# A change to a kernel

A Trainium2 kernel in Tile for eight cores. Each change is traced through the code before it is run; then its result is given, and at the end why.

## The inputs

From the reference program:

~~~python
kernel_name = 'mk_adj_preln_d4_adj_r2_f5057c'
~~~

The reference program's inputs, by name, type and shape, before any split over the cores:

~~~text
x: bfloat16 [4096, 128]
adj: bfloat16 [4096, 4096]
L0_gnn_W: bfloat16 [128, 256]
L0_gnn_b: bfloat16 [128]
L1_gnn_W: bfloat16 [128, 128]
L1_gnn_b: bfloat16 [128]
L2_gnn_W_msg: bfloat16 [128, 128]
L2_gnn_b_msg: bfloat16 [128]
L2_gnn_W_ih: bfloat16 [384, 128]
L2_gnn_W_hh: bfloat16 [384, 128]
L2_gnn_b_ih: bfloat16 [384]
L2_gnn_b_hh: bfloat16 [384]
L3_gnn_W1: bfloat16 [128, 128]
L3_gnn_b1: bfloat16 [128]
L3_gnn_W2: bfloat16 [128, 128]
L3_gnn_b2: bfloat16 [128]
~~~

## The kernel

This version passes the check below. Parts that the changes do not touch are left out, as marked.

~~~python
from contextlib import ExitStack, nullcontext
import concourse.bass as bass
from concourse import mybir
from concourse.masks import make_identity
F32 = mybir.dt.float32
BF16 = mybir.dt.bfloat16
FP16 = mybir.dt.float16
U16 = mybir.dt.uint16
U32 = mybir.dt.uint32
ALU = mybir.AluOpType
ACT = mybir.ActivationFunctionType
AX = mybir.AxisListType
# ... lines 13 to 18 left out
def kernel(tc, ins, outs):
    nc = tc.nc
    out = outs[0]
    P = 128
    V, S, G, T = nc.vector, nc.scalar, nc.gpsimd, nc.tensor
# ... lines 24 to 30 left out
    with ExitStack() as es:
        es.enter_context(order)
        manual(E.PE)
        keep = es.enter_context(tc.sbuf_pool(name="keep", bufs=1))
        work = es.enter_context(tc.sbuf_pool(name="work", bufs=2))
        tiny = es.enter_context(tc.sbuf_pool(name="tiny", bufs=6))
# ... lines 37 to 47 left out
        row = lambda n: ins[n].rearrange("(o d) -> o d", o=1)
        col = lambda n: ins[n].rearrange("(d o) -> d o", o=1)
        def load_adj(r, cs=slice(0, 4)):
            return nc.sync.dma_start(out=adj_nat[r][:, cs, :], in_=adj_v[:, cs, r * 512 : (r + 1) * 512])
# ... lines 52 to 54 left out
        b0r = load("b0r", [1, P], row("L0_gnn_b"), nc.scalar)
        ones = keep.tile([P, P], BF16, name="ones")
        V.memset(ones[:], 1.0)
        eps5 = keep.tile([P, 1], F32, name="eps5")
        V.memset(eps5[:], 1e-5)
        eps10 = keep.tile([P, 1], F32, name="eps10")
        V.memset(eps10[:], 1e-10)
        scr = keep.tile([P, 2], F32, name="scr")
        S.activation(out=scr[:, :1], in_=eps5[:], func=ACT.Abs_reciprocal_sqrt)
        mhp = keep.tile([P, 4], F32, name="mhp")
        V.memset(mhp[:], -0.5)
# ... lines 66 to 72 left out
        V.tensor_copy(out=c32e[:], in_=c32[:96, :])
# ... lines 74 to 80 left out
        def rsqrt_act(dst, v, bias=0.0):
            S.activation(out=dst, in_=v, func=ACT.Abs_reciprocal_sqrt, bias=bias)
        def layer_norm(x, dst, extra=None, pool=False):
            n = len(x)
            st = tiny.tile([P, 4, 6], F32, name="st")
            mv = tiny.tile([P, 4, 2], F32, name="mv")
            for c in range(n):
                V.bn_stats(out=st[:, c, :], in_=x[c])
                V.bn_aggr(out=mv[:, c, :], in_=st[:, c, :])
            rs = tiny.tile([P, 4], F32, name="rs")
            if pool:
                ve = tiny.tile([P, 4], F32, name="ve")
                V.tensor_scalar_add(out=ve[:, :n], in0=mv[:, :n, 1], scalar1=1e-5)
                G.tensor_tensor(out=rs[:, :n], in0=ve[:, :n], in1=mhp[:, :n], op=ALU.pow)
            else:
                rsqrt_act(rs[:, :n], mv[:, :n, 1], eps5[:])
            xm = work.tile([P, 4, P], F32, name="xm", tag="xm")
            for c in range(n):
                V.tensor_scalar(out=xm[:, c, :], in0=x[c], scalar1=mv[:, c, 0:1], scalar2=0.0, op0=ALU.subtract, op1=ALU.max)
            last = None
            for c in range(n):
                if extra is None:
                    last = V.tensor_scalar(out=dst[c], in0=xm[:, c, :], scalar1=rs[:, c : c + 1], scalar2=None, op0=ALU.mult)
                else:
                    last = V.tensor_scalar(out=dst[c], in0=xm[:, c, :], scalar1=rs[:, c : c + 1], scalar2=extra[:, c : c + 1], op0=ALU.mult, op1=ALU.mult)
            return last, rs
        def ln_stats(x):
            n = len(x)
            st = tiny.tile([P, 4, 6], F32, name="st")
            mv = tiny.tile([P, 4, 2], F32, name="mv")
            for c in range(n):
                V.bn_stats(out=st[:, c, :], in_=x[c])
            for c in range(n):
                V.bn_aggr(out=mv[:, c, :], in_=st[:, c, :])
            rs = tiny.tile([P, 4], F32, name="rs")
            rsqrt_act(rs[:, :n], mv[:, :n, 1], eps5[:])
            xm = work.tile([P, 4, P], F32, name="xm", tag="xm")
            for c in range(n):
                V.tensor_scalar(out=xm[:, c, :], in0=x[c], scalar1=mv[:, c, 0:1], scalar2=0.0, op0=ALU.subtract, op1=ALU.max)
            return rs, xm
        def ln_out(stats, dst, extra=None):
            rs, xm = stats
            for c in range(len(dst)):
                if extra is None:
                    last = V.tensor_scalar(out=dst[c], in0=xm[:, c, :], scalar1=rs[:, c : c + 1], scalar2=None, op0=ALU.mult)
                else:
                    last = V.tensor_scalar(out=dst[c], in0=xm[:, c, :], scalar1=rs[:, c : c + 1], scalar2=extra[:, c : c + 1], op0=ALU.mult, op1=ALU.mult)
            return last
# ... lines 129 to 138 left out
        G.iota(shifts[:], [[1, 7]], base=5, channel_multiplier=0, allow_small_or_imprecise_dtypes=True)
        prow = keep.tile([P, 4], U32, name="prow")
        G.iota(prow[:], [[0, 4]], base=0, channel_multiplier=32, allow_small_or_imprecise_dtypes=True)
        bitm = keep.tile([P, 7], U32, name="bitm")
        G.memset(bitm[:], 1)
        m05 = keep.tile([P, 1], F32, name="m05")
        G.memset(m05[:], -0.5)
# ... lines 146 to 149 left out
        def bit_codes(dst, src):
            b = tiny.tile([P, 4, 7], U32, name="bits", bufs=2)
            V.tensor_tensor(out=b[:], in0=src.unsqueeze(2).to_broadcast([P, 4, 7]), in1=shifts[:].unsqueeze(1).to_broadcast([P, 4, 7]), op=ALU.logical_shift_right)
            V.tensor_scalar(out=b[:], in0=b[:], scalar1=1, scalar2=None, op0=ALU.bitwise_and)
            V.tensor_scalar(out=dst, in0=b[:], scalar1=2.0, scalar2=-1.0, op0=ALU.mult, op1=ALU.add)
        code32 = keep.tile([P, 32], F32, name="code32")
        G.iota(code32[:], [[1, 32]], base=0, channel_multiplier=0, allow_small_or_imprecise_dtypes=True)
        def agg_mm(ps, h, src, r, t, start, stop):
            T.matmul(ps[:], lhsT=src, rhs=adjT[r][:, t, h * 256 : (h + 1) * 256], start=start, stop=stop)
        def evac_T(ps, name):
            sb = work.tile([P, 256], BF16, name=name)
            S.copy(out=sb[:], in_=ps[:, :256])
            return sb
        waits = {}
        def send_half(cc, h, hall, src):
            with tc.issue_after(waits[id(cc)].ins) if h else nullcontext():
                incs = []
                for c in (2 * h, 2 * h + 1):
                    incs.append(cc.remote_dma_broadcast_einops(hall[:, c], src[:, c, :], remote_sem=cc.sems[c], repeat="R p d -> S p R d"))
                for c in (2 * h, 2 * h + 1):
                    waits[id(cc)] = cc.wait_inc(cc.sems[c], incs[c % 2], acquire=[hall[:, c]])
        def send_chunk(cc, c, hall, src):
            return cc.remote_dma_broadcast_einops(hall[:, c], src[:, c, :], remote_sem=cc.sems[c], repeat="R p d -> S p R d")
        def wait_chunks(cc, h, hall, incs):
            for i in range(2):
                waits[id(cc)] = cc.wait_inc(cc.sems[2 * h + i], incs[i], acquire=[hall[:, 2 * h + i]])
# ... lines 176 to 182 left out
        dd = keep.tile([P, 4], F32, name="dd")
# ... lines 184 to 188 left out
        with tc.psum_pool(name="psF", bufs=1, reuse_waits="tile") as psF:
# ... lines 190 to 212 left out
            def AG(r, ts=(0, 1, 2, 3), cs=range(4)):
                for c in cs:
# ... lines 215 to 221 left out
            def bcast_row(t, rw):
                pb = psF.tile([P, P], F32, name="pb", tag="o", bufs=3)
                mm = T.matmul(pb[:], lhsT=ones[:1, :], rhs=rw[:], start=True, stop=True)
                tc.add_manual_dep(mm.ins, ag_last.ins.name, NOSYNC, reason="aggregation first")
                S.copy(out=t[:], in_=pb[:])
            def own_part(h):
                T.matmul(aggs[h][:, :, :P], lhsT=ones[:1, :], rhs=b0r[:].unsqueeze(1).to_broadcast([1, 2, P]), start=True, stop=True)
# ... lines 229 to 231 left out
            for i in range(24):
                pt = psF.tile([P, 512], F32, name="ptx", tag="ptb", bufs=3) if i % 8 == 0 else pt
                T.matmul(pt[:, :P], lhsT=ones[:], rhs=ones[:], start=True, stop=True)
            transF(S.copy, w0T[:], [w0n[:, :P], w0n[:, P:]])
            for i in range(10):
                pt = psF.tile([P, 512], F32, name="ptx", tag="ptb", bufs=3) if i == 0 else pt
                T.matmul(pt[:, :P], lhsT=ones[:], rhs=ones[:], start=True, stop=True)
# ... lines 239 to 245 left out
            TR(0, (0,))
            project(0)
            transF(V.tensor_copy, h0T[:, 256:], [h0[:, c, :] for c in range(2, 4)])
            TR(0, (1,))
            hW_last = project(1)
            with tc.collective(replica_groups=GROUPS, shared_outs=[t[:] for t in h_all0], sems=2) as cc:
                inc = [cc.remote_dma_broadcast_einops(h_all0[h][:], hW[:, 2 * h : 2 * h + 2, :], remote_sem=cc.sems[h], repeat="R p c d -> S p R c d") for h in range(2)]
                for h in range(2):
                    cc.wait_inc(cc.sems[h], inc[h], acquire=[h_all0[h][:]])
            def after_h0(d):
                tc.add_manual_dep(d.ins, hW_last.ins.name, SYNC, reason="first exchange first")
            for r in range(3, 7):
                after_h0(load_adj(r))
            after_h0(load_adj(7, slice(0, 2)))
            after_h0(load_adj(7, slice(2, 4)))
            def load_late(name, shape, src):
                t = keep.tile(shape, BF16, name=name)
                after_h0(nc.sync.dma_start(out=t[:], in_=src))
                return t
            b1r = load_late("b1r", [1, P], row("L1_gnn_b"))
            w1n = load_late("w1n", [P, P], ins["L1_gnn_W"][:, :])
            wmn = load_late("wmn", [P, P], ins["L2_gnn_W_msg"][:, :])
            wih = load_late("wih", [P, 3, P], ins["L2_gnn_W_ih"].rearrange("(g o) d -> o g d", g=3))
            whh = load_late("whh", [P, 3, P], ins["L2_gnn_W_hh"].rearrange("(g o) d -> o g d", g=3))
            bmc_bf = load_late("bmc_bf", [P, 1], col("L2_gnn_b_msg"))
            after_h0(nc.sync.dma_start(out=brow[0:1, 0:384], in_=row("L2_gnn_b_ih")))
            after_h0(nc.sync.dma_start(out=brow[1:2, 0:256], in_=row("L2_gnn_b_hh")[:, 0:256]))
# ... lines 273 to 279 stand in the diff
                for j in range(4):
                    it = G.iota(lo[:, j, :, :, 0], [[1, 8], [32, 128]], base=8 * j, channel_multiplier=0, allow_small_or_imprecise_dtypes=True)
                    if i or j > 1:
                        after_h0(it)
            after_h0(G.memset(X_all[:], 0.0))
            TR(1)
            own_part(0); own_part(1)
            TR(2)
            for r in range(3):
                AG(r, (0, 1))
            AG(0, (2, 3)); AG(1, (2, 3)); TR(3); AG(2, (2, 3)); TR(4); AG(3); TR(5); AG(4); TR(6); AG(5)
            TR_half(7, 0); TR_half(7, 1)
            for h in range(2):
                AG(6, cs=(2 * h, 2 * h + 1)); ag_last = AG(7, cs=(2 * h, 2 * h + 1))
            manual(E.PE, E.DVE, E.Activation)
            def upd0(h):
                hs = slice(2 * h, 2 * h + 2)
                V.scalar_tensor_tensor(out=x1[:, hs, :], in0=aggs[h][:, :, :P], scalar=0.0, in1=x_bf[:, hs, :], op0=ALU.max, op1=ALU.add)
            with tc.collective(replica_groups=GROUPS, shared_outs=[hA1[:, c] for c in range(4)], sems=4) as cc:
                def deg(h):
                    rsqrt_act(dinv[:, 2 * h : 2 * h + 2], aggs[h][:, :, P], one1[:])
                    return S.copy(out=rsum[:, 2 * h : 2 * h + 2], in_=aggs[h][:, :, P])
                def upd0c(c):
                    V.scalar_tensor_tensor(out=x1[:, c, :], in0=aggs[0][:, c, :P], scalar=0.0, in1=x_bf[:, c, :], op0=ALU.max, op1=ALU.add)
                upd0c(0)
                deg(0)
                ln = ln_stats([x1[:, 0, :]])
                upd0c(1)
                ln_out(ln, [g1[:, 0, :]], dinv[:, 0:1])
                incs = [send_chunk(cc, 0, hA1, g1)]
# ... lines 310 to 321 left out
                incs.append(send_chunk(cc, 1, hA1, g1))
                wait_chunks(cc, 0, hA1, incs)
# ... lines 324 to 327 left out
                send_half(cc, 1, hA1, g1)
            rsqrt_act(dd[:], rsum[:])
            V.tensor_mul(out=sqrs[:], in0=rsum[:], in1=dd[:])
        with tc.psum_pool(name="psum", bufs=2, reuse_waits="tile") as psum:
            def trans(dst, srcs, eng=V):
                pt = psum.tile([P, 1024], BF16, name="pt", tag="o")
                for i, s in enumerate(srcs):
                    T.transpose(pt[:, i * P : (i + 1) * P], s, ident[:])
                (V.tensor_copy if eng is V else S.copy)(out=dst, in_=pt[:, : len(srcs) * P])
            def aggregate(h_all, extra=None, hooks={}, post_jA=None, post_jAB=None):
                ps = [psum.tile([P, 256], F32, name=f"agg{h}", tag="agg") for h in range(2)]
                for t in range(2):
                    for h in range(2):
                        for r in range(8):
                            agg_mm(ps[h], h, h_all[:, t, r, :], r, t, r == 0 and t == 0, False)
                        if t == 1 and (post_jA, post_jAB)[h] is not None:
                            (post_jA, post_jAB)[h]()
                for h in range(2):
                    n = 0
                    for t in range(2):
                        for r in range(8):
                            last = r == 7 and t == 1
                            if last and extra is not None:
                                extra(ps[h], h)
                            if h == 1 and n in hooks:
                                hooks[n](ps)
                            agg_mm(ps[h], h, h_all[:, 2 + t, r, :], r, 2 + t, False, last)
                            n += 1
                return ps
            def keep_warm(n, tag="o"):
                ws = psum.tile([P, 512], F32, name="ws", tag=tag)
                for i in range(n):
# ... lines 360 to 366 stand in the diff
            def side_work():
                with tc.issue_after(l0_last.ins):
                    cnat = tiny.tile([P, 4, 7], BF16, name="cnat", bufs=1)
                    bit_codes(cnat[:], prow[:])
                    V.tensor_tensor(out=bitm[:], in0=bitm[:], in1=shifts[:], op=ALU.logical_shift_left)
# ... lines 372 to 378 stand in the diff
                    dg = keep.tile([P, P], BF16, name=f"dg{c}")
                    V.tensor_copy(out=dg[:], in_=dgf[:])
                    dgl = keep.tile([P, P], BF16, name=f"dgl{c}")
                    V.tensor_sub(out=dgl[:], in0=dgf[:], in1=dg[:])
                    dgs.append((dg, dgl))
            def side_work2():
                ptc = psum.tile([28, 4, P], BF16, name="ptc", tag="o")
                for k in range(4):
                    T.transpose(ptc[:, k, :], codes0[:, k, :], ident[:])
                S.copy(out=ctab[:28], in_=ptc[:])
            def own_rows(ps, h):
                for i in range(2):
                    T.matmul(ps[:, i * P : (i + 1) * P], lhsT=g1[:, 2 * h + i, :], rhs=ident[:], start=False, stop=True, skip_group_check=True)
            aTl = {}
            o1 = {}
            def evacA(ps):
                aTl[0] = evac_T(ps[0], "aT")
            def dense1(h):
                o = psum.tile([P, 2, P], F32, name="o")
                for i in range(2):
                    T.matmul(o[:, i, :], lhsT=aTl[h][:, i * P : (i + 1) * P], rhs=w1mT[:, :P], start=True, stop=True)
                o1[h] = o
            agg1 = aggregate(hA1, own_rows, hooks={0: evacA, 4: lambda ps: dense1(0)}, post_jA=side_work)
            h2T = keep.tile([P, 512], BF16, name="h2T")
            def h2_trans(h):
                trans(h2T[:, h * 256 : (h + 1) * 256], [h2[:, 2 * h + i, :] for i in range(2)])
            x2 = keep.tile([P, 4, P], F32, name="x2")
# ... lines 406 to 408 left out
            def hh_mm(h):
                hhs[h] = work.tile([P, 2, P], F32, name="hh")
                for i in range(2):
                    c = 2 * h + i
                    V.scalar_tensor_tensor(out=hhs[h][:, i, :], in0=o1[h][:, i, :], scalar=dinv[:, c : c + 1], in1=b1b[:], op0=ALU.mult, op1=ALU.add)
            sst = {}
            def norm_in(h):
                sqs = work.tile([P, P], F32, name="sqs")
                ss = tiny.tile([P, 2], F32, name="ss")
                for i in range(2):
                    S.activation(out=sqs[:], in_=hhs[h][:, i, :], func=ACT.Square, accum_out=ss[:, i : i + 1])
                sst[h] = ss
            def norm_rs(h, i, n):
                ssc = tiny.tile([P, 2], F32, name="ssc")
                V.tensor_scalar_max(out=ssc[:, :n], in0=sst[h][:, i : i + n], scalar1=1e-24)
                rn = tiny.tile([P, 2], F32, name="rn")
                rsqrt_act(rn[:, :n], ssc[:, :n])
                return rn
            def norm_x(c, rn, i):
                V.scalar_tensor_tensor(out=x2[:, c, :], in0=hhs[c // 2][:, c % 2, :], scalar=rn[:, i : i + 1], in1=x1[:, c, :], op0=ALU.mult, op1=ALU.add)
            gates = []
            def gate_bias(h):
                grz = psum.tile([P, 2, 2, P], F32, name="grz", tag="grz")
                gn = psum.tile([P, 2, 2, P], F32, name="gn", tag="gn")
                brz = brow[:, 0:256].rearrange("k (g d) -> k g d", g=2).unsqueeze(2).to_broadcast([2, 2, 2, P])
                bn = brow[:, 256:512].rearrange("k (g d) -> k g d", g=2).unsqueeze(2).to_broadcast([2, 2, 2, P])
                T.matmul(grz[:], lhsT=ones[:2, :], rhs=brz, start=True, stop=True)
                T.matmul(gn[:], lhsT=ones[:2, :], rhs=bn, start=True, stop=True)
                gates.append((grz, gn))
# ... lines 438 to 444 left out
            with tc.collective(replica_groups=GROUPS, shared_outs=[hA2[:, c] for c in range(4)], sems=4) as cc:
# ... lines 446 to 449 left out
                aTl[1] = evac_T(agg1[1], "aT")
# ... lines 451 to 453 left out
                keep_warm(2, "agg")
# ... lines 455 to 457 left out
                incs = [send_chunk(cc, 0, hA2, h2)]
                lb = ln_stats([x2[:, 1, :]])
                ln_out(lb, [h2[:, 1, :]])
                incs.append(send_chunk(cc, 1, hA2, h2))
                wait_chunks(cc, 0, hA2, incs)
# ... lines 463 to 470 left out
                send_half(cc, 1, hA2, h2)
            S.activation(out=scr[:, 0:1], in_=rsl[:, 0:1], func=ACT.Sigmoid)
            dbc = keep.tile([P, 512], F32, name="dbc")
            def dbc_mm():
                for h in range(2):
                    dbp = psum.tile([P, 256], F32, name="dbp", tag="o")
                    for i in range(2):
                        dg, dgl = dgs[2 * h + i]
                        T.matmul(dbp[:, i * P : (i + 1) * P], lhsT=ones[:], rhs=dg[:], start=True, stop=False)
                        T.matmul(dbp[:, i * P : (i + 1) * P], lhsT=ones[:], rhs=dgl[:], start=False, stop=True)
                    S.copy(out=dbc[:, h * 256 : (h + 1) * 256], in_=dbp[:])
            msg = {}
            def msg_mm(h):
                mT = psum.tile([P, 256], F32, name="mT", tag="o")
                T.matmul(mT[:], lhsT=w1mT[:, P:], rhs=aTl[h][:], start=True, stop=True)
                msgT = work.tile([P, 256], BF16, name="msgT")
                S.activation(out=msgT[:], in_=mT[:], func=ACT.Relu, bias=bmc[:])
                msg[h] = msgT
            def gate_mm(h):
                grz, gn = gates[h]
                for i in range(2):
                    T.matmul(grz[:, :, i, :], lhsT=msg[h][:, i * P : (i + 1) * P], rhs=wgT[:, 0:256], start=False, stop=True, skip_group_check=True)
                for i in range(2):
                    T.matmul(gn[:, 0, i, :], lhsT=msg[h][:, i * P : (i + 1) * P], rhs=wgT[:, 256:384], start=False, stop=True, skip_group_check=True)
            rg, zg, zn, nn, u1 = {}, {}, {}, {}, {}
            def gru_gates(h):
                grz = gates[h][0]
                rg[h] = work.tile([P, 2, P], F32, name="rg")
                S.activation(out=rg[h][:], in_=grz[:, 0], func=ACT.Sigmoid)
                zg[h] = work.tile([P, 2, P], F32, name="zg")
                S.activation(out=zg[h][:], in_=grz[:, 1], func=ACT.Sigmoid)
                zn[h] = work.tile([P, 2, P], F32, name="zn")
                S.activation(out=zn[h][:], in_=grz[:, 1], func=ACT.Sigmoid, scale=-1.0)
                nn[h] = work.tile([P, 2, P], F32, name="nn")
                u1[h] = work.tile([P, 2, P], F32, name="u1")
            def gru_t(h):
                V.tensor_tensor(out=rg[h][:], in0=rg[h][:], in1=gates[h][1][:, 1], op=ALU.mult)
            def gru_t2(h):
                V.tensor_tensor(out=rg[h][:], in0=rg[h][:], in1=gates[h][1][:, 0], op=ALU.add)
            def gru_n(h):
                return S.activation(out=nn[h][:], in_=rg[h][:], func=ACT.Tanh)
            def gru_u(h, eng):
                hs = slice(2 * h, 2 * h + 2)
# ... lines 514 to 544 stand in the diff
            gW = late.tile([P, 4, P], BF16, name="gW")
            y_all = [late.tile([P, 8, 2, P], BF16, name=f"y_all{h}") for h in range(2)]
            hG = [t[:].rearrange("p r c d -> p (r c d)").rearrange("p (c r d) -> p c r d", c=2, r=8) for t in y_all]
            gTs, gWp = {}, {}
            def gw_T(h):
                gt = psum.tile([P, 256], BF16, name="gt", tag="gn")
                for i in range(2):
                    T.transpose(gt[:, i * P : (i + 1) * P], g3[:, 2 * h + i, :], ident[:])
                gTs[h] = gt
            def gw_Tc(h):
                t = work.tile([P, 256], BF16, name="aT")
                S.copy(out=t[:], in_=gTs[h][:])
                gTs[h] = t
            def gw_mm(h):
                gWp[h] = psum.tile([P, 256], F32, name="gwp", tag="gn")
                for i in range(2):
                    T.matmul(gWp[h][:, i * P : (i + 1) * P], lhsT=gTs[h][:, i * P : (i + 1) * P], rhs=w32[:], start=True, stop=True)
            def gw_out(h):
                S.copy(out=gW[:, 2 * h : 2 * h + 2, :], in_=gWp[h][:].rearrange("p (c d) -> p c d", c=2))
            def gw_tx(cc, h, k):
                return [cc.remote_dma_broadcast_einops(hG[h][:, c % 2], gW[:, c, :], remote_sem=cc.sems[k + c % 2], repeat="R p d -> S p R d") for c in (2 * h, 2 * h + 1)]
            def gw_wt(cc, h, k, incs):
                for i in range(2):
                    cc.wait_inc(cc.sems[k + i], incs[i], acquire=[hG[h][:, i]])
            tab = dram.tile([4096, P], BF16, name="tab")
            tab_v = tab[:].rearrange("(p c r) d -> p c r d", p=P, c=4)
            def tab_out(h):
                d = nc.sync.dma_start(out=tab_v[:, 2 * h : 2 * h + 2], in_=hG[h])
                if h:
                    for e in dup_d:
                        tc.add_manual_dep(d.ins, e.ins.name, NOSYNC, reason="small copies first")
            x3 = keep.tile([P, 4, P], F32, name="x3")
            g3 = keep.tile([P, 4, P], BF16, name="g3")
            hA3 = gathered("hA3")
            def gates_A(ps):
                gate_mm(0)
                gru_gates(0)
            def late_A(ps):
                h2_trans(1)
            def late_B(ps):
                gate_h(1)
            def first_A(ps):
                evacA(ps)
                h2_trans(0)
            def msg_A(ps):
                msg_mm(0)
                gate_h(0)
            agg2 = aggregate(hA2, hooks={0: first_A, 4: msg_A, 9: gates_A, 10: late_A, 14: late_B})
            with tc.collective(replica_groups=GROUPS, shared_outs=[hA3[:, c] for c in range(4)] + [hG[0][:, 0], hG[0][:, 1]], sems=6) as cc:
                gru_u(0, G)
                gru_t(0)
                gru_t2(0)
                gru_n(0)
                aTl[1] = work.tile([P, 256], BF16, name="aT")
                S.copy(out=aTl[1][:], in_=agg2[1][:])
# ... lines 600 to 625 stand in the diff
                    gwi = gw_tx(cc, 0, 4)
                    gw_wt(cc, 0, 4, gwi)
            tab_out(0)
            zT = keep.tile([P, 2, 256], BF16, name="zT")
# ... lines 630 to 648 stand in the diff
            def own_z(c):
                return zT[:].rearrange("p h d -> p (h d)")[:, c * P : (c + 1) * P]
            def half_z(pd, c, j, k, first=True):
                T.matmul(pd, lhsT=own_z(c), rhs=z_all[:, j, 4 * k : 4 * k + 4, :], start=first, stop=not first)
            def half_x(pd, j, k):
                rows = 64 if j >= 2 and k else 96
                T.matmul(pd, lhsT=c32e[:rows], rhs=X_all[:rows, j, 4 * k : 4 * k + 4, :], start=False, stop=True)
            def half_x2(pd, j, k, first):
                rows = slice(64 * k, 64 * k + 64)
                T.matmul(pd, lhsT=c32[rows, :], rhs=X_all[rows, j, 4 * k : 4 * k + 4, :], start=first, stop=not first)
            def dup_x(j):
                dup_d.append(nc.sync.dma_start(out=X_all[64:97, j, 4:8, :], in_=X_all[0:33, j, 4:8, :]))
            def key_hi(c, j):
                return keys[c % 2][:, j, :].bitcast(FP16).rearrange("p (n two) -> p n two", two=2)[:, :, 1]
            def key_out(dst, pd, c):
                S.activation(out=dst, in_=pd, func=ACT.Identity, scale=2.0, bias=nsq[:, c : c + 1])
            def key_max(c, j):
                V.max(out=top2[:, c, 8 * j : 8 * j + 8], in_=keys[c % 2][:, j, :])
            def sq_mm(h):
                sp = psum.tile([33, 256], F32, name="sp", tag="o")
                T.matmul(sp[:], lhsT=mhalf[:], rhs=zsqs[h][:], start=True, stop=True)
                sps[h] = sp
            def sq_a(h):
                V.tensor_copy(out=X[:, h, :], in_=sps[h][:])
            def sq_b(h):
                V.tensor_sub(out=X[32:33, h, :], in0=sps[h][32:33, :], in1=X[32:33, h, :])
            sqcs = {}
            def own_sq_mm(h):
                sqcs[h] = psum.tile([P, 2], F32, name="sqc", tag="o" if h else "agg")
                for i in range(2):
                    T.matmul(sqcs[h][:, i : i + 1], lhsT=zsqs[h][:, i * P : (i + 1) * P], rhs=mhalf[:, :1], start=True, stop=True)
            def own_sq(h):
                V.tensor_scalar(out=nsq[:, 2 * h : 2 * h + 2], in0=sqcs[h][:], scalar1=2.0 * SQ_SCALE, scalar2=-KEY_SHIFT, op0=ALU.mult, op1=ALU.add)
            with tc.collective(replica_groups=GROUPS, shared_outs=[z_all[:, c] for c in range(4)] + [X_all[:33, c] for c in range(4)] + [hG[1][:, 0], hG[1][:, 1]], sems=10) as cc:
                def tx(dst, src, h, k):
                    zi = src[:].rearrange("p h (c d) -> p (h c) d", c=2)
                    return [cc.remote_dma_broadcast_einops(dst[: src.shape[0], c], zi[:, c], remote_sem=cc.sems[k + c], repeat="R p d -> S p R d") for c in (2 * h, 2 * h + 1)]
                def wt(dst, h, k, incs):
# ... lines 687 to 695 stand in the diff
                z_evac(agg3, 1)
                sq_mm(0)
                z_mm(1)
                gw_T(1)
                sq_a(0)
                own_sq_mm(0)
                sq_b(0)
                gw_Tc(1)
                gw_mm(1)
                z_out(1)
                gw_out(1)
                own_sq(0)
                early = [[psum.tile([P, 512], F32, name="pd0", tag=t) for t in ("grz", "gn")] for u in range(2)]
                def early_z(u):
                    for k in range(2):
                        half_z(early[u][k][:], 0, u, k)
                def early_x(u):
                    for k in range(2):
                        half_x(early[u][k][:], u, k)
                        key_out(key_hi(0, u)[:, k * 512 : (k + 1) * 512], early[u][k][:], 0)
                early_z(0)
                with tc.issue_after(w.ins):
# ... lines 718 to 725 stand in the diff
                    i3 = tx(X_all, X, 1, 4)
                    w = wt(z_all, 1, 0, i1)
                    w = wt(X_all, 1, 4, i3)
                    gwi = gw_tx(cc, 1, 8)
                    gw_wt(cc, 1, 8, gwi)
                early_z(1)
                early_x(1)
                for j in range(4):
                    dup_x(j)
                tab_out(1)
                key_max(0, 0)
                own_sq_mm(1)
                own_sq(1)
                key_max(0, 1)
            x3b = keep.tile([P, 4, P], F32, name="x3b")
            for c in range(4):
                d = G.tensor_tensor(out=x3b[:, c, :], in0=x3[:, c, :], in1=b2b[:], op=ALU.add)
                tc.add_manual_dep(d.ins, g3_last.ins.name, SYNC, reason="behind layer 3's features")
        top = keep.tile([P, 4, 8], F32, name="top")
        idx = keep.tile([P, 4, 4], U32, name="idx")
        qi = keep.tile([P, 4, 4], U32, name="qi")
        mask = late.tile([P, 16, 32], F32, name="mask")
        ohT = late.tile([P, 16, P], BF16, name="ohT")
        gk = [[late.tile([P, P], BF16, name=f"gk{c}_{k}") for k in range(4)] for c in range(4)]
        sw = keep.tile([P, 16], F32, name="sw")
        de = keep.tile([P, 4], F32, name="de")
        ratio = keep.tile([P, 4], F32, name="ratio")
# ... lines 753 to 756 left out
        G.tensor_tensor(out=rinv[:], in0=dd[:], in1=dd[:], op=ALU.mult)
# ... lines 758 to 761 left out
        for c in range(4):
            G.memset(code[c][:], 0.0)
        manual(E.PE, E.DVE, E.Activation, E.Pool)
        with tc.psum_pool(name="psD", bufs=3, reuse_waits="tile") as psD:
            agg4b = [psD.tile([P, 512], F32, name=f"agg4{h}", tag=f"agg4{h}", bufs=1) for h in range(2)]
            agg4 = [t[:, :256] for t in agg4b]
            def unit(c, j):
# ... lines 769 to 774 left out
                else:
                    z_first = j % 2 == 0
                    if z_first:
                        for k in range(2):
                            half_z(pd[:, k, :], c, j, k)
                    for k in range(2):
                        half_x2(pd[:, k, :], j, k, not z_first)
                    if not z_first:
# ... lines 783 to 787 left out
            def idx_(c, eng=G):
# ... lines 789 to 792 left out
            def gather(c, k):
                G.indirect_dma_start(
# ... lines 795 to 799 left out
            def bits(c):
                V.tensor_tensor(out=bt[:, c], in0=idx[:, c, :].unsqueeze(2).to_broadcast([P, 4, 7]), in1=bitm[:].unsqueeze(1).to_broadcast([P, 4, 7]), op=ALU.bitwise_and)
            def code_(c):
                S.activation(out=codes[c], in_=bt[:, c], func=ACT.Sign, bias=m05[:])
            def code_v1(c):
                V.tensor_scalar(out=codes[c], in0=bt[:, c], scalar1=0, scalar2=None, op0=ALU.is_gt)
            def code_v2(c):
                V.tensor_scalar(out=codes[c], in0=codes[c], scalar1=2.0, scalar2=-1.0, op0=ALU.mult, op1=ALU.add)
            def mask_q():
                V.tensor_scalar(out=qi[:], in0=idx[:], scalar1=31, scalar2=None, op0=ALU.bitwise_and)
            def mask_h(h):
                V.tensor_tensor(
                    out=mask[:, 8 * h : 8 * h + 8, :],
                    in0=code32[:].unsqueeze(1).to_broadcast([P, 8, 32]),
                    in1=qi[:, 2 * h : 2 * h + 2, :].rearrange("p c k -> p (c k)").unsqueeze(2).to_broadcast([P, 8, 32]),
                    op=ALU.is_equal,
                )
            def mask_w(h, eng=V):
                hs = slice(8 * h, 8 * h + 8)
                eng.tensor_tensor(out=mask[:, hs, :], in0=mask[:, hs, :], in1=sw[:, hs].unsqueeze(2).to_broadcast([P, 8, 32]), op=ALU.mult)
# ... lines 820 to 841 left out
            def onehot_T2b(c, eng=S):
                if eng is S:
                    S.activation(out=ohT[:, c * 4 : (c + 1) * 4, :], in_=po2[c][:], func=ACT.Relu, bias=m6[:])
                else:
                    V.tensor_scalar(out=ohT[:, c * 4 : (c + 1) * 4, :], in0=po2[c][:], scalar1=-6.0, scalar2=0.0, op0=ALU.add, op1=ALU.max)
            d2 = tiny.tile([P, 16], F32, name="d2", bufs=1)
            rs2 = tiny.tile([P, 4], F32, name="rs2", bufs=1)
            def d2v(c0, n):
                return d2[:, 4 * c0 : 4 * (c0 + n)]
            def d2_a(c0, n, eng=G):
                topv = top[:, c0 : c0 + n, :].bitcast(FP16).rearrange("p c (k two) -> p c k two", two=2)[:, :, :4, 1]
                eng.tensor_scalar(out=d2v(c0, n).rearrange("p (c k) -> p c k", c=n), in0=topv, scalar1=KEY_SHIFT, scalar2=0.0, op0=ALU.add, op1=ALU.min)
            def d2_b(c0, n, eng=G):
                eng.tensor_scalar(out=d2v(c0, n), in0=d2v(c0, n), scalar1=-65504.0, scalar2=None, op0=ALU.max)
            def weights(c0, n):
                cs = slice(c0, c0 + n)
                dv = d2[:, 4 * c0 : 4 * (c0 + n)]
                S.activation(out=dv, in_=dv, func=ACT.Ln, scale=-1.0, bias=eps10[:])
# ... lines 860 to 862 left out
                for c in range(c0, c0 + n):
                    S.activation(out=rs2[:, c : c + 1], in_=rs2[:, c : c + 1], func=ACT.Ln, scale=rinv[:, c : c + 1], bias=one1[:])
                S.activation(out=ratio[:, cs], in_=rs2[:, cs], func=ACT.Exp, scale=-0.5)
            def weights_a(c):
                dv = d2[:, 4 * c : 4 * c + 4]
                S.activation(out=dv, in_=dv, func=ACT.Ln, scale=-1.0, bias=eps10[:])
# ... lines 869 to 874 left out
            def weights_c1(c):
                S.activation(out=rs2[:, c : c + 1], in_=rs2[:, c : c + 1], func=ACT.Ln, scale=rinv[:, c : c + 1], bias=one1[:])
# ... lines 877 to 889 left out
            with tc.collective(replica_groups=GROUPS, shared_outs=[ratA[:], rat_all[:, 2], rat_all[:, 3]] + [hA4[:, c] for c in range(4)] + [t[:] for t in y_all], sems=9) as cc:
# ... lines 891 to 895 left out
                for n, (c, j) in enumerate(units):
# ... lines 897 to 913 left out
                    elif n == 9:
# ... lines 915 to 917 left out
                        scale_own(0, G)
# ... lines 919 to 928 left out
                    elif n == 12:
# ... lines 930 to 932 left out
                        scale_own(1, G)
                        gi.append(tx_g4(1))
# ... lines 935 to 965 left out
                gi.append(tx_g4(2))
# ... lines 967 to 999 left out
                gi.append(tx_g4(3))
# ... lines 1001 to 1005 left out
                mask_h(1); mask_w(1, G)
# ... lines 1007 to 1016 left out
                def sel_(h):
                    hs = slice(8 * h, 8 * h + 8)
                    V.tensor_tensor(out=sel[:, hs, :], in0=prs[h][:], in1=mask[:, hs, :], op=ALU.mult)
                def wv_a(h):
                    hs = slice(8 * h, 8 * h + 8)
                    V.tensor_reduce(out=wv[:, hs], in_=sel[:, hs, :], axis=AX.X, op=ALU.add)
# ... lines 1023 to 1032 left out
                def y_out(c):
                    h, i = divmod(c, 2)
                    V.scalar_tensor_tensor(out=y[:, c, :], in0=agg4b[h][:, i * P : (i + 1) * P], scalar=de[:, c : c + 1], in1=x3b[:, c, :], op0=ALU.mult, op1=ALU.add)
# ... lines 1036 to 1038 left out
                V.tensor_mul(out=de[:], in0=ratio[:], in1=dd[:])
# ... lines 1040 to 1057 left out
~~~

## The check

Each version is built for the chip and then run in the instruction-level simulator with its race detector on. The run must end, and the outputs must be finite and agree with the reference within bounds. A version can fail by a data race, a semaphore race, a deadlock, NaN or inf, wrong values, a read of memory that it has not written, or a refusal by the build. The simulator fills memory that was never written with NaN and refuses most reads of bytes that still belong to an earlier tile. Tile gives a tile its slot at its first write; tiles of one tag take their slots in the order in which the code first writes them, while other ready work may be reordered; a deadlock over slots is found when the kernel is built.

## Change 1, to the kernel above

~~~diff
--- before.py
+++ after.py
@@ -273,7 +273,7 @@
             after_h0(nc.sync.dma_start(out=brow[1:2, 384:512], in_=row("L2_gnn_b_hh")[:, 256:384]))
             w31 = load_late("w31", [P, P], ins["L3_gnn_W1"][:, :])
             w32 = load_late("w32", [P, P], ins["L3_gnn_W2"][:, :])
-            b31c_bf = load_late("b31c_bf", [P, 1], col("L3_gnn_b1"))
+            b31r = load_late("b31r", [1, P], row("L3_gnn_b1"))
             b2r = load_late("b2r", [1, P], row("L3_gnn_b2"))
             for i in range(2):
                 lo = keys[i][:].bitcast(U16).rearrange("p j (r q two) -> p j r q two", r=8, two=2)
@@ -360,7 +360,6 @@
                     T.matmul(ws[:], lhsT=ident[:], rhs=adjT[i % 8][:, 0, :], start=True, stop=True)
             keep_warm(1)
             bmc = keep.tile([P, 1], F32, name="bmc")
-            b31c = keep.tile([P, 1], F32, name="b31c")
             ctab = keep.tile([P, 4, P], BF16, name="ctab")
             G.memset(ctab[:], 0.0)
             dgs = []
@@ -372,7 +371,6 @@
                     for k in range(4):
                         V.tensor_copy(out=codes0[:, k, 7 * k : 7 * k + 7], in_=cnat[:, k, :])
                     V.tensor_copy(out=bmc[:], in_=bmc_bf[:])
-                    V.tensor_copy(out=b31c[:], in_=b31c_bf[:])
                 for c in range(4):
                     dgf = work.tile([P, P], F32, name="dgf")
                     V.tensor_scalar_mul(out=dgf[:], in0=ident[:], scalar1=dd[:, c : c + 1])
@@ -514,31 +512,30 @@
                 eng.tensor_tensor(out=u1[h][:], in0=zg[h][:], in1=h2[:, hs, :], op=ALU.mult)
                 eng.tensor_tensor(out=u1[h][:], in0=u1[h][:], in1=x2[:, hs, :], op=ALU.add)
             def gru_x(h):
-                hs = slice(2 * h, 2 * h + 2)
-                V.tensor_mul(out=nn[h][:], in0=nn[h][:], in1=zn[h][:])
-                V.tensor_add(out=x3[:, hs, :], in0=nn[h][:], in1=u1[h][:])
+                for i in range(2):
+                    V.tensor_mul(out=nn[h][:, i, :], in0=nn[h][:, i, :], in1=zn[h][:, i, :])
+                for i in range(2):
+                    V.tensor_add(out=x3[:, 2 * h + i, :], in0=nn[h][:, i, :], in1=u1[h][:, i, :])
             stats = {}
-            def ln3_stats(h):
-                st = tiny.tile([P, 4, 6], F32, name="st")
-                mv = tiny.tile([P, 4, 2], F32, name="mv")
-                for i in range(2):
-                    V.bn_stats(out=st[:, i, :], in_=x3[:, 2 * h + i, :])
-                for i in range(2):
-                    V.bn_aggr(out=mv[:, i, :], in_=st[:, i, :])
-                rs = tiny.tile([P, 4], F32, name="rs")
-                ve = tiny.tile([P, 4], F32, name="ve")
-                V.tensor_scalar_add(out=ve[:, :2], in0=mv[:, :2, 1], scalar1=1e-5)
-                G.tensor_tensor(out=rs[:, :2], in0=ve[:, :2], in1=mhp[:, :2], op=ALU.pow)
-                xm = work.tile([P, 4, P], F32, name="xm", tag="xm")
-                for i in range(2):
-                    V.tensor_scalar(out=xm[:, i, :], in0=x3[:, 2 * h + i, :], scalar1=mv[:, i, 0:1], scalar2=0.0, op0=ALU.subtract, op1=ALU.max)
-                stats[h] = (rs, xm)
-            def ln3_out(h):
-                rs, xm = stats[h]
-                for i in range(2):
-                    c = 2 * h + i
-                    last = V.tensor_scalar(out=g3[:, c, :], in0=xm[:, i, :], scalar1=rs[:, i : i + 1], scalar2=dd[:, c : c + 1], op0=ALU.mult, op1=ALU.mult)
-                return last
+            def ln3_stats(c):
+                st = tiny.tile([P, 6], F32, name="st3")
+                mv = tiny.tile([P, 2], F32, name="mv3")
+                V.bn_stats(out=st[:], in_=x3[:, c, :])
+                V.bn_aggr(out=mv[:], in_=st[:])
+                rs = tiny.tile([P, 1], F32, name="rs3")
+                if c < 2:
+                    ve = tiny.tile([P, 1], F32, name="ve3")
+                    V.tensor_scalar_add(out=ve[:], in0=mv[:, 1:2], scalar1=1e-5)
+                    G.tensor_tensor(out=rs[:], in0=ve[:], in1=mhp[:, :1], op=ALU.pow)
+                else:
+                    rsqrt_act(rs[:], mv[:, 1:2], eps5[:])
+                stats[c] = (rs, mv)
+            xm3 = {}
+            def ln3_max(c):
+                xm3[c] = work.tile([P, P], F32, name=f"xm3{c % 2}")
+                V.tensor_scalar(out=xm3[c][:], in0=x3[:, c, :], scalar1=stats[c][1][:, 0:1], scalar2=0.0, op0=ALU.subtract, op1=ALU.max)
+            def ln3_out(c):
+                return V.tensor_scalar(out=g3[:, c, :], in0=xm3[c][:], scalar1=stats[c][0][:, 0:1], scalar2=dd[:, c : c + 1], op0=ALU.mult, op1=ALU.mult)
             nat_es.close()
             late = es.enter_context(tc.sbuf_pool(name="late", bufs=1, reuse_waits="tile"))
             hA4 = gathered("hA4", late)
@@ -600,26 +597,36 @@
                 msg_mm(1)
                 gru_x(0)
                 ln3_stats(0)
+                ln3_stats(1)
+                ln3_max(0)
+                ln3_max(1)
                 side_work2()
-                keep_warm(1)
                 gate_mm(1)
                 gru_gates(1)
                 keep_warm(6)
                 gru_u(1, G)
                 gru_t(1)
-                ln3_out(0)
-                send_half(cc, 0, hA3, g3)
+                incs = []
+                for c in range(2):
+                    ln3_out(c)
+                    incs.append(send_chunk(cc, c, hA3, g3))
+                wait_chunks(cc, 0, hA3, incs)
                 gw_T(0)
                 keep_warm(2)
                 gru_t2(1)
                 gru_n(1)
+                rsqrt_act(scr[:, 1:2], eps5[:])
                 gw_Tc(0)
                 dbc_mm()
                 gw_mm(0)
+                gru_x(1)
+                ln3_stats(2)
+                ln3_stats(3)
                 S.preload_act_table_set("natural_log_exp_and_others")
-                gru_x(1)
-                ln3_stats(1)
-                g3_last = ln3_out(1)
+                ln3_max(2)
+                ln3_max(3)
+                ln3_out(2)
+                g3_last = ln3_out(3)
                 send_half(cc, 1, hA3, g3)
                 gw_out(0)
                 with tc.issue_after(waits[id(cc)].ins):
@@ -630,19 +637,20 @@
             X = keep.tile([33, 2, 256], FP16, name="X")
             nsq = keep.tile([P, 4], F32, name="nsq")
             z_all = gathered("z_all")
-            zsqs, zf, xrs, sps = {}, {}, {}, {}
+            zsqs, sps = {}, {}
             dup_d = []
             def z_evac(ps, h):
                 aT = work.tile([P, 256], BF16, name="aT")
                 V.tensor_tensor(out=aT[:], in0=ps[h][:], in1=dbc[:, h * 256 : (h + 1) * 256], op=ALU.mult)
                 aTl[h] = aT
+            zp = {}
+            def z_bias(h):
+                zp[h] = psum.tile([P, 256], F32, name="zp", tag="o")
+                T.matmul(zp[h][:].rearrange("p (c d) -> p c d", c=2), lhsT=b31r[:], rhs=ones[:1, :].unsqueeze(1).to_broadcast([1, 2, P]), start=True, stop=False)
             def z_mm(h):
-                zp = psum.tile([P, 256], F32, name="zp", tag="o")
-                T.matmul(zp[:], lhsT=w31[:], rhs=aTl[h][:], start=True, stop=True)
-                zf[h] = work.tile([P, 256], F32, name="zf")
-                S.activation(out=zf[h][:], in_=zp[:], func=ACT.Identity, bias=b31c[:])
+                T.matmul(zp[h][:], lhsT=w31[:], rhs=aTl[h][:], start=False, stop=True)
+                V.scalar_tensor_tensor(out=zT[:, h, :], in0=zp[h][:], scalar=0.1, in1=zp[h][:], op0=ALU.mult, op1=ALU.max)
             def z_out(h):
-                V.scalar_tensor_tensor(out=zT[:, h, :], in0=zf[h][:], scalar=0.1, in1=zf[h][:], op0=ALU.mult, op1=ALU.max)
                 zsq = work.tile([P, 256], F32, name="zsq")
                 S.activation(out=zsq[:], in_=zT[:, h, :], func=ACT.Square)
                 zsqs[h] = zsq
@@ -687,9 +695,13 @@
                     for c in (2 * h, 2 * h + 1):
                         w = cc.wait_inc(cc.sems[k + c], incs[c % 2], acquire=[dst[:33, c] if dst is X_all else dst[:, c]])
                     return w
+                def z_first(ps):
+                    z_evac(ps, 0)
+                    z_bias(0)
                 def zA(ps):
                     z_mm(0)
-                agg3 = aggregate(hA3, hooks={0: lambda ps: z_evac(ps, 0), 4: zA})
+                    z_bias(1)
+                agg3 = aggregate(hA3, hooks={0: z_first, 4: zA})
                 z_out(0)
                 i0 = tx(z_all, zT, 0, 0)
                 w = wt(z_all, 0, 0, i0)
@@ -718,8 +730,8 @@
                     i2 = tx(X_all, X, 0, 4)
                     i1 = tx(z_all, zT, 1, 0)
                     w = wt(X_all, 0, 4, i2)
+                early_x(0)
                 sq_mm(1)
-                early_x(0)
                 sq_a(1)
                 sq_b(1)
                 with tc.issue_after(w.ins):
~~~

### Trace

1. The hunks, in order.
- `b31r` [1,P] from `row("L3_gnn_b1")` replaces the column load.
- `b31c` and its copy go.
- `gru_x` becomes per chunk. `ln3_stats`, `ln3_max` and `ln3_out` take a chunk c, with new tags st3, mv3, rs3, ve3 (tiny) and xm30, xm31 (work).
- In the layer 3 collective, one `keep_warm(1)` goes, chunks 0 and 1 are sent one by one on `cc.sems[0]` and `[1]`, and `rsqrt_act(scr[:, 1:2], eps5[:])` is added.
- `z_bias` opens a PSUM tile of tag "o", `z_mm` accumulates on it, and a Vector instruction reads PSUM directly into zT. `zf` goes.
- Hooks `z_first` and `zA` call `z_bias`.
- `early_x(0)` moves before `sq_mm(1)`.

2. Who writes `b31r` before its first read? `load_late("b31r", [1, P], row("L3_gnn_b1"))` allocates the tile and issues the DMA, in the same form as `b2r`. The matmul uses `lhsT=b31r[:]`, K=1, M=128, and `ones[:1, :]` broadcast to [1,2,128], N=256. The output is [128,2,128] fp32, 1 KiB, inside one bank. The value at (m,n) is b31[m]. z is held transposed with features on partitions, as the old `bias=b31c[:]` also assumed. The bias is right, and both operands start at partition 0.

3. Do the removed names leave readers? `b31c` was read in the old `z_mm`, which is replaced, and written in `side_work`, which is cut. `zf` was read in the old `z_out`, and that line is cut. `zf` and `xrs` show no other use in the printed lines; the omitted lines cannot be checked.

4. `gru_x(0)`: i=0 multiplies nn[0][:,0], i=1 multiplies nn[0][:,1], and the adds write x3[:,0] and x3[:,1]. For h=1 the adds write chunks 2 and 3. These are the bytes the old slices covered. `ln3_stats(0)` and `(1)` then read x3[:,0] and x3[:,1], already written.

5. Statistics by chunk. For c=0, bn_stats fills st [P,6], bn_aggr fills mv [P,2], ve = mv[:,1:2]+1e-5, and GpSimd raises it to `mhp[:, :1]` = -0.5. All of these are in SBUF. For c=2, `rsqrt_act(rs[:], mv[:, 1:2], eps5[:])` gives the same function with the epsilon as bias. At most four tiles of each small tag fit in bufs=6. xm30 serves chunks 0 and 2, xm31 serves chunks 1 and 3, with two slots each. No slot is reused, so `ln3_out(3)` still reads its own xm3 and rs. SBUF gains about 2 KiB from xm3 and loses two 1 KiB zf slots; the total cannot be formed from the printed lines.

6. Can sending by chunk upset semaphores? `send_chunk(cc, 0, hA3, g3)` increments sems[0] and chunk 1 increments sems[1]. `wait_chunks(cc, 0, hA3, incs)` waits on sems[0] with incs[0] and on sems[1] with incs[1], and acquires hA3[:,0] and hA3[:,1]. `send_half(cc, 1, ...)` keeps sems 2 and 3 behind `waits[id(cc)]`, which `wait_chunks` has just set. `gw_tx(cc, 0, 4)` keeps 4 and 5 of the six. Each wait has its own increment.

7. ACT order in that block is Tanh, the scr table touch, the gt copy, two dbc copies, the rsqrts of chunks 2 and 3, then the table preload. `scr` is [P,2], so column 1 exists. The rsqrts need Vector's gru_x(1), which needs Tanh and GpSimd's u1, all earlier. No cycle appears.

8. Does the lost `keep_warm(1)` break tag "o"? The order is now mT(1), ptc, ws(6), ws(2), dbp, dbp, zp0, zp1, sp0, sp1, sqc1. ws(6) needs mT(1), released by the Relu on ACT. ws(2) needs ptc, copied by ACT before gru_gates(1). zp0 and zp1 need the dbp tiles, read by `S.copy` into dbc. sp0 needs zp0, released by z_mm(0)'s Vector read; sp1 needs zp1, likewise. sqc1 needs sp0, read by sq_a(0) and sq_b(0). Each release stands ahead of the instruction that needs it.

9. Can another group's start clear the bias? `z_bias(0)` runs at hook n=0, while ps[1] is open under tag "agg". The zp tile has a bank of its own. The Trainium skill's PSUM page states that `first_mm` clears only the bank of its output. z_bias starts with True and z_mm uses `start=False, stop=True` over the same 256 columns, so z is added to the bias. `zA` opens zp1 in the other slot after z_mm(0). The sums are right in PSUM.

10. The evacuation is new: `V.scalar_tensor_tensor(out=zT[:, h, :], in0=zp[h][:], scalar=0.1, in1=zp[h][:], op0=ALU.mult, op1=ALU.max)`. Are its operands legal? Both tensor inputs are the PSUM tile. Formerly both were `zf[h]` in SBUF. The same PSUM page says a VectorE instruction may take at most one tensor input from PSUM; given two, the second reads as zeros, with no error. The listed exceptions are pointer scalars and the MATCH_VALUE_LOAD pairs, and this is neither. Other printed sites pair PSUM with SBUF: `sq_b` with X, `gru_t` with rg, `hh_mm` with b1b.

11. Follow z = 2: the intended result is max(0.2, 2) = 2, and with a zero second input it is max(0.2, 0) = 0.2. For z = -1: intended max(-0.1, -1) = -0.1, obtained 0. Both halves h=0 and h=1 suffer. zT feeds z_all, zsq and the keys, so negative features vanish and the distances, neighbours and weights change. The values stay finite. A builder check could refuse the instruction first, but no printed line shows one.

12. `early_x(0)` before `sq_mm(1)`: its half_x reads X_all[:, 0], behind `w = wt(X_all, 0, 4, i2)`. That needs the peers' X half 0, produced by sq_a(0) and sq_b(0), and nothing of sq_mm(1). `key_out` uses nsq[:,0], set by own_sq(0). The later send i3 follows on every core, so no circle forms between cores.

13. Weighing. Slots, semaphores and accumulation all close. The one fault is the instruction with two PSUM inputs, met on every schedule if the rule is enforced as stated. The likeliest form is finite wrong values in z and in everything picked from it; a refusal by the builder comes next. A simulator that serves both reads would let the version pass. The forecast is wrong values.

Verdict before the run: it gives wrong values (chance of passing: 40 in 100).

### Result

The version was refused by the build.

~~~text
AssertionError: scalar_tensor_tensor: in0 and in1 cannot both be in PSUM; an instruction reads at most one non-scalar input from PSUM (copy one to SBUF first)
~~~

## Trying a fix

Step 10 already found this: the message's `in0` and `in1` are both `zp[h][:]` in `z_mm`, two PSUM tensors where one is allowed. The repair must put one in SBUF; `zT[:, h, :]` can hold 0.1 z, without a new tile.

~~~diff
--- before.py
+++ after.py
@@ -650,5 +650,6 @@
             def z_mm(h):
                 T.matmul(zp[h][:], lhsT=w31[:], rhs=aTl[h][:], start=False, stop=True)
-                V.scalar_tensor_tensor(out=zT[:, h, :], in0=zp[h][:], scalar=0.1, in1=zp[h][:], op0=ALU.mult, op1=ALU.max)
+                V.tensor_scalar(out=zT[:, h, :], in0=zp[h][:], scalar1=0.1, scalar2=None, op0=ALU.mult)
+                V.tensor_tensor(out=zT[:, h, :], in0=zT[:, h, :], in1=zp[h][:], op=ALU.max)
             def z_out(h):
                 zsq = work.tile([P, 256], F32, name="zsq")
~~~

Each Vector instruction now reads one PSUM tensor. Rounding 0.1 z to BF16 before the maximum leaves the final BF16 result unchanged, since rounding is monotone. Tile orders the two instructions, and both precede `z_out`, so no slot, engine wait or SBUF byte is added. The refusal may have hidden an SBUF total that `xm30` and `xm31` exceed, or a fault in the bias matmul or moved `early_x(0)`; a pass is likelier. Chance of passing: 82 in 100.

The patched version passed the check.

The run confirms that moving one operand to SBUF cures the refusal; the patched version was not run on a chip. The bias matmul and the direct PSUM read stay; only the single-instruction evacuation is given up. The forecast's "no slot, engine wait or SBUF byte is added" is too wide: the maximum reads `zT[:, h, :]`, so Vector must wait for its own first write. No other printed place needs mending.

## Why change 1 failed

A VectorE instruction may take at most one tensor input from PSUM. The PSUM page of the Trainium skill gives this limit, and the builder enforces it; that both operands are the same tile does not help. Before the change `zf[h]` protected these lines: ScalarE read `zp` with `func=ACT.Identity, bias=b31c[:]` into a `work` tile in SBUF, and Vector read that tile twice. The change dropped this copy when the bias moved into `z_bias`.

On a chip. The build refuses this version, so no program exists and nothing reaches a chip.

The trace in hindsight. Step 10 found the instruction and the rule, and its comparison with `sq_b`, `gru_t` and `hh_mm`, each pairing one PSUM operand with an SBUF one, supported them. The slip came in steps 11 and 13: it was assumed that the instruction would be built and that its second input would come back as zero, so wrong values were ranked above a refusal.

The skill page's sentence about zeros describes hardware, while the check lists a refusal by the build among the ways in which a version fails. The memory of both inputs is fixed by `psum.tile`, so a builder can see the breach, and a build check comes before any value.

Steps 2, 4 and 9 hold, and the pass of the patched version, which keeps the bias matmul, agrees with them.

To carry over. When a change removes an SBUF copy of a PSUM tile, check every Vector instruction that read the copy for two PSUM tensor inputs, the same tile twice included. Where operand memories are visible at build time, forecast a refusal before wrong values.
